# A change to a kernel

A Trainium2 kernel in raw Bass. Each change is traced through the code before it is run; then its result is given, and at the end why.

## The inputs

From the reference program:

~~~python
kernel_name = 'mk_decoder_postln_d1_seqx_r4_c090d8'
~~~

The reference program's inputs, by name, type and shape:

~~~text
x: float32 [4, 512, 512]
ctx_2048: float32 [4, 64, 512]
L0_attn_Wq: float32 [512, 512]
L0_attn_Wk: float32 [512, 512]
L0_attn_Wv: float32 [512, 512]
L0_attn_Wo: float32 [512, 512]
L0_xattn_ln_w: float32 [512]
L0_xattn_ln_b: float32 [512]
L0_xattn_wq: float32 [2048, 512]
L0_xattn_wq_scale: float32 []
L0_xattn_q_in_scale: float32 [512]
L0_xattn_wqx: float32 [2048, 512]
L0_xattn_wqx_scale: float32 []
L0_xattn_qx_in_scale: float32 [512]
L0_xattn_wk: float32 [1024, 512]
L0_xattn_wk_scale: float32 []
L0_xattn_k_in_scale: float32 [512]
L0_xattn_wv: float32 [1024, 512]
L0_xattn_wv_scale: float32 []
L0_xattn_v_in_scale: float32 [512]
L0_xattn_w_kv_x: float32 [2048, 512]
L0_xattn_qln_w: float32 [128]
L0_xattn_qln_b: float32 [128]
L0_xattn_kln_w: float32 [128]
L0_xattn_kln_b: float32 [128]
L0_xattn_qxln_w: float32 [128]
L0_xattn_qxln_b: float32 [128]
L0_xattn_kxln_w: float32 [128]
L0_xattn_kxln_b: float32 [128]
L0_xattn_wproj: float32 [512, 4096]
L0_xattn_proj_w_scale: float32 []
L0_xattn_proj_in_scale: float32 []
L0_xattn_proj_smooth: float32 [4096]
L0_ffn_w_gate_up: float32 [4096, 512]
L0_ffn_w_down: float32 [512, 2048]
~~~

## The kernel

This version passes the check below. Parts that the changes do not touch are left out, as marked.

~~~python
from contextlib import ExitStack
import concourse.bass as bass
from concourse import mybir
F32 = mybir.dt.float32
F16 = mybir.dt.float16
BF16 = mybir.dt.bfloat16
U16 = mybir.dt.uint16
ALU = mybir.AluOpType
ACT = mybir.ActivationFunctionType
AX = mybir.AxisListType
RADD = bass.bass_isa.ReduceOp.add
RMAX = bass.bass_isa.ReduceOp.max
P = 128
NB = 4
S = 512
D = 512
KT = D // P
ST = S // P
NG = 8
SC = 64
# ... lines 21 to 27 left out
Q, QX, K, V = range(4)
WCOL = {Q: (0, 256), QX: (256, 512), K: (512, 640), V: (640, 768)}
# ... lines 30 to 41 left out
    def sync(self):
        self.eng.wait_ge(self.sem, self.base + self.n)
# ... lines 44 to 49 left out
def build(nc, a, out):
    ctx = ExitStack()
    with ctx:
        def sem(name):
            return ctx.enter_context(nc.semaphore(name))
        def sb(stack, name, shape, dt=F32):
            return stack.enter_context(nc.sbuf_tensor(name, shape, dt))
        bank = [ctx.enter_context(nc.psum_tensor(f"bank{i}", [P, 512], F32)) for i in range(8)]
        S0, S1, T0, T1, OB, P0, P1, MB = bank
        SB_, TB_ = [S0, S1], [T0, T1]
        MBh = MB[:, :].bitcast(BF16)
        x1 = sb(ctx, "x1", [P, NB * ST, D])
        identf = sb(ctx, "identf", [P, P])
        identb = sb(ctx, "identb", [P, P], BF16)
        lnc = sb(ctx, "lnc", [P, 2, KT])
        insc = sb(ctx, "insc", [P, 4, KT])
        rinsc = sb(ctx, "rinsc", [P, 4, KT])
        srel = sb(ctx, "srel", [P, 4, KT])
        smax = sb(ctx, "smax", [P, 4])
        smaxp = sb(ctx, "smaxp", [P, 4])
        rsmax = sb(ctx, "rsmax", [P, 4])
        hln = sb(ctx, "hln", [P, 8])
        hlk = sb(ctx, "hlk", [P, 1])
        hlq = sb(ctx, "hlq", [P, 4])
        scal = sb(ctx, "scal", [P, 6])
        gain = sb(ctx, "gain", [P, 6])
        gain2 = sb(ctx, "gain2", [P, 6])
        vgain = sb(ctx, "vgain", [P, 1])
        pscale = sb(ctx, "pscale", [P, 1])
        cst = sb(ctx, "cst", [P, 6, 8])
        CEPS, CPOW = cst[:, 2, 0:6], cst[:, 4, 0:6]
        asum = sb(ctx, "asum", [P, NB, 2])
        asum1 = sb(ctx, "asum1", [P, NB, 2])
        asum2 = sb(ctx, "asum2", [P, 2])
        asum3 = sb(ctx, "asum3", [P, 2])
        wsc = sb(ctx, "wsc", [P, 2])
        winv = sb(ctx, "winv", [P, 2])
        mv = sb(ctx, "mv", [P, ST, 2])
        bnA = sb(ctx, "bnA", [P, ST, 6])
        vE = sb(ctx, "vE", [P, ST])
        rstd = sb(ctx, "rstd", [P, ST])
        yb0 = sb(ctx, "yb0", [P, D], BF16)
        yb = sb(ctx, "yb", [P, D], BF16)
        ymag = sb(ctx, "ymag", [P, D], BF16)
        yck = sb(ctx, "yck", [P, D], BF16)
        ysum = sb(ctx, "ysum", [P, D])
        stageAB = ExitStack()
        XQ = sb(stageAB, "XQ", [P, 4, KT, NB * S], BF16)
        stA = ExitStack()
        Wq, Wk, Wv, Wo = (sb(stA, f"W{c}", [P, KT, D]) for c in "qkvo")
        xT = sb(stA, "xT", [P, 2, KT, S])
        qm = sb(stA, "qm", [P, ST, D])
        kA = sb(stA, "kA", [P, ST, D])
        vT = sb(stA, "vT", [P, KT, S])
        pA = sb(stA, "pA", [P, KT, D])
        xn = sb(stA, "xn", [P, ST, D])
        xL = sb(stA, "xL", [P, KT, S])
# ... lines 107 to 112 left out
        stB = ExitStack()
        wst = sb(stB, "wst", [P, KT, NW])
        wh = sb(stB, "wh", [P, KT, NW], F16)
        wl = sb(stB, "wl", [P, KT, NW], F16)
        wpst = sb(stB, "wpst", [P, 4, D])
        wp = sb(stB, "wp", [P, 4, D], BF16)
        wkx = sb(stB, "wkx", [P, KT, 256])
        cT = sb(stB, "cT", [P, KT, NB * SC])
        rsmn = sb(stB, "rsmn", [P, D])
        rsm = sb(stB, "rsm", [P, D])
        raw = sb(stB, "raw", [P, D])
        nq = sb(stB, "nq", [P, 2, D])
        KV = sb(stB, "KV", [P, 2, ST, 256])
        kn = sb(stB, "kn", [P, ST, P])
        KVX = sb(stB, "KVX", [SC, 2, 256])
        kxn = sb(stB, "kxn", [SC, P])
        qT = sb(stB, "qT", [P, 4, S])
        kT = sb(stB, "kT", [P, S])
        kxT = sb(stB, "kxT", [P, SC])
        pr = sb(stB, "pr", [P, 2, S])
        prT = sb(stB, "prT", [P, 2, 2, ST, P])
        px = sb(stB, "px", [P, 2, ST, SC])
        pxT = sb(stB, "pxT", [SC, 2, ST, P])
        bnB = sb(stB, "bnB", [P, 6, 6])
        mvB = sb(stB, "mvB", [P, 6, 2])
        pad = sb(stB, "pad", [P, 1])
        gvar = sb(stB, "gvar", [P, 2, 6])
        rdev = sb(stB, "rdev", [P, 6])
        nmx = sb(stB, "nmx", [P, ST, 2])
        su = sb(stB, "su", [P, ST, 4])
        ri = sb(stB, "ri", [P, 4])
        xmx = sb(stB, "xmx", [P, 2, ST])
        on = sb(stB, "on", [P, D])
        cq = sb(stB, "cq", [P, 2, D], BF16)
        cqT = sb(stB, "cqT", [P, 4, P], BF16)
        wa = sb(stB, "wa", [P, (W1 + W2)])
        stB.close()
        stageAB.close()
        stC = ExitStack()
        wch = sb(stC, "wch", [P, NCH, F])
        wgu = sb(stC, "wgu", [P, KT, 2 * F], BF16)
        wdn = sb(stC, "wdn", [P, FT, D], BF16)
        y = sb(stC, "y", [P, D])
        xi = sb(stC, "xi", [P, D])
        xib = sb(stC, "xib", [P, D], BF16)
        xiT = sb(stC, "xiT", [P, 2, KT, P], BF16)
        hs = sb(stC, "hs", [P, 2, D])
# ... lines 160 to 173 left out
        names = """small_loaded x_loaded w_loadedq w_loadedk w_loadedv w_loadedo ctx_loaded gain_stored gain_loaded
            wst_loaded wkx_loaded wpst_loaded
            consts_set ident_set insc_ready hlq_ready insc_max smax_ready gain_rows
            dve_own act_own pool_own
            qA_made kA_made sA_made vA_made mA_made yA_made xA_turned
            qA_out kA_out pA_exp vA_out mA_out xA_out
            maxA_ready pA_scaled yA_added varA_ready rstdA_ready xn_ready xq_ready
            scores_made proj_q_made proj_kv_made kvx_made av_made pt_made qt_made kt_made kxt_made
            xs_made pxt_made ct_made out_made
            max_ready exp_done raw_out kv_out kvx_out qt_out kt_out kxt_out ct_out pt_out pxt_out xexp_done
            bn_ready stats_ready nq_ready xs_sub xs_sum norm_done yck_ready cq_ready acc_done
            wh_ready wl_ready wp_ready rsm_ready
# ... lines 186 to 192 left out
        block = ctx.enter_context(nc.Block())
# ... lines 194 to 201 left out
        def _(sp):
            def load_xT(b, slot):
                sp.dma_start(xT[:, slot], a["xT"][b].rearrange("(k p) n -> p k n", p=P)).then_inc(xt_loaded[slot], 16)
            load_xT(0, 0)
            sp.dma_start(Wq[:], ktile(a["Wq"])).then_inc(s["w_loadedq"], 16)
            sp.dma_start(Wk[:], ktile(a["Wk"])).then_inc(s["w_loadedk"], 16)
            sp.dma_start(Wv[:], ktile(a["Wv"])).then_inc(s["w_loadedv"], 16)
            for dst, name in ((lnc[:], "lnc"), (insc[:], "insc"), (hln[:], "hln"), (scal[:], "scal"), (sm8[:], "smooth")):
                sp.dma_start(dst, a[name]).then_inc(s["small_loaded"], 16)
            sp.dma_start(Wo[:], ktile(a["Wo"])).then_inc(s["w_loadedo"], 16)
            for b in range(NB):
                sp.dma_start(x1[:, b * ST:(b + 1) * ST], a["x"][b].rearrange("(t p) n -> p t n", p=P)).then_inc(s["x_loaded"], 16)
            load_xT(1, 1)
            for b in range(2, NB):
                sp.wait_ge(s["vA_made"], ST * (b - 1))
                load_xT(b, b % 2)
# ... lines 218 to 231 stand in the diff
                sp.dma_start(wkx[:], a["wkvx"][g].rearrange("(k p) n -> p k n", p=P)).then_inc(s["wkx_loaded"], 16)
                if not first:
                    sp.wait_ge(s["wp_ready"], g)
                sp.dma_start(wpst[:], a["wproj"][g].rearrange("(k p) n -> p k n", p=P)).then_inc(s["wpst_loaded"], 16)
                if not first:
                    sp.wait_ge(s["rsm_ready"], g)
                sp.dma_start(rsmn[:], scratch[g].partition_broadcast(P)).then_inc(s["gain_loaded"], 16)
            abs1 = a["wgu"].rearrange("(n r) (c w) -> n (r c) w", n=TT, w=W1)
            abs2 = a["wdn"].rearrange("(n r) (c w) -> n (r c) w", n=TT, w=W2)
            def load_abs(n, first=False):
                if not first:
                    sp.wait_ge(s["abs_made"], n)
# ... lines 244 to 249 stand in the diff
                load_group(g, False, False)
                for b in range(NB):
                    load_abs(g * NB + (b - 1))
            load_abs(TT - 1)
            sp.wait_ge(s["proj_kv_made"], 4 * TT)
            for c in range(12):
                if c >= NCH:
                    sp.wait_ge(s["tern_int"], c - NCH + 1)
                dst = wch[:, c % NCH, :]
                if c < 8:
                    src = ktile(a["wgu"])[:, c // 2, (c % 2) * F:(c % 2 + 1) * F]
                else:
                    src = ktile(a["wdn"])[:, (c - 8) * 4:(c - 7) * 4, :]
                    dst = dst.rearrange("p (k n) -> p k n", k=4)
                sp.dma_start(dst, src).then_inc(chunk_loaded[c % NCH], 16)
            ov = out.rearrange("b (t p) n -> (b t) p n", p=P)
            sp.wait_ge(s["yo_ready"], 1)
            sp.dma_start(ov[0], yo[:, 0]).then_inc(out_stored[0], 16)
            sp.wait_ge(s["yo_ready"], 2)
            sp.dma_start(ov[1], yo[:, 1]).then_inc(out_stored[1], 16)
            with sp.Fori(1, NB * ST // 2) as t2:
                for par in range(2):
                    sp.wait_ge(s["yo_ready"], t2 * 2 + (par + 1))
                    sp.dma_start(ov[t2 * 2 + par], yo[:, par]).then_inc(out_stored[par], 16)
            for par in range(2):
                sp.wait_ge(out_stored[par], 16 * NB * ST // 2)
        @block.tensor
        def _(pe):
# ... lines 278 to 282 left out
            def turn_xn(b):
                for k in range(KT):
# ... lines 285 to 287 left out
                    for t in range(ST):
                        ins = nc.tensor.transpose(bank[4 + k][:, t * P:(t + 1) * P], xn[:, t, k * P:(k + 1) * P], identf[:])
                    ins.then_inc(s["xA_turned"], 1)
            def stage_a(b, slot, first):
# ... lines 292 to 306 left out
                for e in range(KT):
                    if not first:
                        pe.wait_ge(s["xA_out"], KT * b + (e + 1 - KT))
# ... lines 310 to 323 left out
            pe.wait_ge(s["ident_set"], 2)
# ... lines 325 to 327 left out
            def proj(n, j, b):
                for c in (Q, QX, K, V):
                    lo, hi = WCOL[c]
                    dst = P0[:, lo:hi] if c in (Q, QX) else P1[:, lo - 512:hi - 512]
                    if c == K:
# ... lines 333 to 339 left out
                    if c == QX:
                        ins.then_inc(s["proj_q_made"], 1)
                ins.then_inc(s["proj_kv_made"], 1)
            def kvx(n, b):
                for k in range(KT):
                    ins = mm(P1[0:SC, 0:256], cT[:, k, b * SC:(b + 1) * SC], wkx[:, k, :], start=(k == 0), stop=(k == KT - 1))
                ins.then_inc(s["kvx_made"], 1)
            def turn_q(n, j):
                pe.wait_ge(s["nq_ready"], 4 * n + j + 1)
                for h in range(4):
                    ins = nc.tensor.transpose(MB[:, h * P:(h + 1) * P], nq[:, j % 2, h * P:(h + 1) * P], identf[:])
                ins.then_inc(s["qt_made"], 1)
            def turn_k(n):
                pe.wait_ge(s["nq_ready"], 4 * n + 4)
                for t in range(ST):
                    ins = nc.tensor.transpose(MB[:, t * P:(t + 1) * P], kn[:, t, :], identf[:])
                ins.then_inc(s["kt_made"], 1)
            def turn_kx(n):
                pe.wait_ge(s["ident_set"], 2)
                pe.wait_ge(s["kt_out"], n + 1)
                nc.tensor.transpose(MB[:, 0:SC], kxn[:, :], identf[0:SC, 0:SC]).then_inc(s["kxt_made"], 1)
            def av(T, st, par, n):
                pe.wait_ge(s["pt_out"], 2 * T + 2)
                pe.wait_ge(s["norm_done"], T) if not (isinstance(T, int) and T == 0) else None
                if st == 0:
                    pe.wait_ge(s["pxt_out"], 2 * n + 2)
                for h in range(2):
                    for t in range(ST):
                        mm(OB[:, h * P:(h + 1) * P], prT[:, st % 2, h, t, :], KV[:, par, t, P:2 * P], start=(t == 0), stop=(t == ST - 1))
                for h in range(2):
                    ins = mm(OB[:, (2 + h) * P:(3 + h) * P], pxT[:, h, st, :], KVX[:, par, P:2 * P], start=True, stop=True)
                ins.then_inc(s["av_made"], 1)
            def turn_c(T, par):
                pe.wait_ge(s["cq_ready"], T + 1)
                for c in range(4):
                    ins = nc.tensor.transpose(MBh[:, c * P:(c + 1) * P], cq[:, par, c * P:(c + 1) * P], identb[:])
                ins.then_inc(s["ct_made"], 1)
            def project_out(T):
                pe.wait_ge(s["ct_out"], T + 1)
                for c in range(4):
                    ins = mm(P0[:, :], cqT[:, c, :], wp[:, c, :], start=(c == 0), stop=(c == 3))
# ... lines 381 to 392 stand in the diff
                proj(0, j, 0)
                if j:
                    if j > 1:
                        pe.wait_ge(s["qt_out"], j - 1)
                    turn_q(0, j - 1)
            pe.wait_ge(s["qt_out"], 3)
            turn_k(0)
            turn_kx(0)
            def pair(g, b, first, last):
                n = 4 * g + b
                nxt = not (last and b == 3)
                for st in range(ST):
                    T = 4 * n + st
                    lead = 4 * b + st if first else 99
                    if st == 0:
                        pe.wait_ge(s["kt_out"], n + 1)
                        pe.wait_ge(s["qt_out"], 4 * n + 3)
                    for h in range(2):
                        if lead >= 1:
                            pe.wait_ge(s["exp_done"], 2 * T + (h - 1))
                        if st == 3 and h == 0:
                            pe.wait_ge(s["qt_out"], 4 * n + 4)
                        mm(SB_[h][:], qT[:, h, st * P:(st + 1) * P], kT[:, :], start=True, stop=True).then_inc(s["scores_made"], 1)
                    def next_proj():
                        if lead >= 3:
                            pe.wait_ge(s["acc_done"], T - 2)
                        pe.wait_ge(s["raw_out"], 4 * n + 4 + st)
# ... lines 420 to 434 stand in the diff
                        if st == 0:
                            pe.wait_ge(s["kxt_out"], n + 1)
                        elif st == 1:
                            pe.wait_ge(s["xs_sub"], n + 1)
                        elif nxt:
                            pe.wait_ge(s["qt_out"], 4 * n + 4 + st - 1)
                        else:
                            pe.wait_ge(s["ct_out"], T - 2)
                        turn_c(T - 2, st % 2)
                    if nxt and st in (1, 2):
                        next_proj()
                    for h in range(2):
                        pe.wait_ge(s["exp_done"], 2 * T + h + 1)
                        if st == 1:
                            pe.wait_ge(s["pxt_out"], 2 * n + h + 1)
                        elif lead >= 1:
                            pe.wait_ge(s["pt_out"], 2 * T + (h - 1))
                        for t in range(ST):
                            ins = nc.tensor.transpose(TB_[h][:, t * P:(t + 1) * P], pr[:, h, t * P:(t + 1) * P], identf[:])
                        ins.then_inc(s["pt_made"], 1)
                        if h == 0 and (st == 0 or nxt):
                            if lead >= 2:
                                pe.wait_ge(s["ct_out"], T - 1)
                            elif st == 0:
                                pe.wait_ge(s["kxt_out"], n + 1)
                            elif st == 1:
                                pe.wait_ge(s["xs_sub"], n + 1)
                            if st == 0:
# ... lines 463 to 471 stand in the diff
                        if b == 0 and st == 2 and not first:
                            pe.wait_ge(s["wp_ready"], g + 1)
                        if lead >= 3 and (st == 0 or not nxt):
                            pe.wait_ge(s["acc_done"], T - 2)
                        pe.wait_ge(s["raw_out"], 4 * n + 4 + (st + 1 if nxt and st else 0))
                        project_out(T - 2)
                    if st == 0:
                        pe.wait_ge(s["qt_out"], 4 * n + 4)
                        pe.wait_ge(s["kxt_out"], n + 1)
                        for h in range(2):
                            for t in range(ST):
                                ins = mm(MB[:, (h * ST + t) * SC:(h * ST + t + 1) * SC], qT[:, 2 + h, t * P:(t + 1) * P], kxT[:, :], start=True, stop=True)
                        ins.then_inc(s["xs_made"], 1)
                        if nxt:
# ... lines 486 to 498 stand in the diff
                pair(0, b, True, False)
            with pe.Fori(1, NG - 1) as g:
                for b in range(NB):
                    pair(g, b, False, False)
            for b in range(NB):
                pair(NG - 1, b, False, True)
            LT = 4 * TT
            pe.wait_ge(s["ct_out"], LT - 2)
            turn_c(LT - 2, 0)
            av(LT - 1, 3, (NB - 1) % 2, TT - 1)
            pe.wait_ge(s["acc_done"], LT - 2)
            project_out(LT - 2)
            turn_c(LT - 1, 1)
            pe.wait_ge(s["acc_done"], LT - 1)
            project_out(LT - 1)
# ... lines 514 to 559 left out
            def two_tiles(t0, first, last):
                for par in range(2):
                    t = t0 + par
                    if not (last and par == 1):
                        gate_up(t + 1, 1 - par, False)
                    down(t, first and par == 0, None if last else par)
# ... lines 566 to 570 left out
        def _(act):
            act_f = nc.scalar.activation
            def copy(dst, src):
                return act_f(dst, src, ACT.Copy)
            def x_out(b):
                for k in range(KT):
                    act.wait_ge(s["xA_turned"], KT * b + k + 1)
                    if b:
                        act.wait_ge(s["xq_ready"], KT * b + (k + 1 - KT))
                    act_f(xL[:, k, :], bank[4 + k][:], ACT.Identity, bias=lnc[:, 1, k:k + 1], scale=lnc[:, 0, k:k + 1]).then_inc(s["xA_out"], 1)
            act.wait_ge(s["small_loaded"], 16 * 5)
            for b in range(NB):
                for i in range(ST):
                    act.wait_ge(s["qA_made"], ST * b + i + 1)
                    copy(qm[:, i, :], bank[i][:]).then_inc(s["qA_out"], 1)
                if b:
                    x_out(b - 1)
                for i in range(ST):
                    act.wait_ge(s["kA_made"], ST * b + i + 1)
                    copy(kA[:, i, :], bank[i][:]).then_inc(s["kA_out"], 1)
                for e in range(KT):
                    act.wait_ge(s["maxA_ready"], KT * b + e + 1)
                    act_f(pA[:, e, :], bank[4 + e][:], ACT.Exp, bias=mxA[:, e:e + 1], scale=0.25, accum_out=suA[:, e:e + 1]).then_inc(s["pA_exp"], 1)
                for f in range(KT):
                    act.wait_ge(s["vA_made"], KT * b + f + 1)
                    copy(vT[:, f, :], bank[f][:]).then_inc(s["vA_out"], 1)
                for f in range(KT):
# ... lines 598 to 611 stand in the diff
                    ins = copy(wp[:, c, :], wpst[:, c, :])
                ins.then_inc(s["wp_ready"], 1)
            def raw_kv(n, j, par):
                act.wait_ge(s["proj_q_made"], 4 * n + j + 1)
                if not (isinstance(n, int) and 4 * n + j == 0):
                    act.wait_ge(s["nq_ready"], 4 * n + j)
                copy(raw[:, :], P0[:, :]).then_inc(s["raw_out"], 1)
                act.wait_ge(s["proj_kv_made"], 4 * n + j + 1)
                copy(KV[:, par, j, :], P1[:, 0:256]).then_inc(s["kv_out"], 1)
            def kvx_out(n, par):
                act.wait_ge(s["kvx_made"], n + 1)
                copy(KVX[:, par, :], P1[0:SC, 0:256]).then_inc(s["kvx_out"], 1)
            def qt_out(n, j):
                act.wait_ge(s["qt_made"], 4 * n + j + 1)
                for c in range(2):
                    ins = act_f(qT[:, 2 * c:2 * c + 2, j * P:(j + 1) * P], MB[:, c * 256:(c + 1) * 256].rearrange("p (h s) -> p h s", h=2),
                                ACT.Identity, scale=hlq[:, 2 * c:2 * c + 1], bias=hlq[:, 2 * c + 1:2 * c + 2])
                ins.then_inc(s["qt_out"], 1)
            def kt_out(n):
                act.wait_ge(s["kt_made"], n + 1)
                act_f(kT[:, :], MB[:, :], ACT.Identity, scale=hlk[:, 0:1], bias=hln[:, 3:4]).then_inc(s["kt_out"], 1)
            def kxt_out(n):
# ... lines 634 to 642 stand in the diff
                if j:
                    qt_out(0, j - 1)
            kt_out(0)
            kxt_out(0)
            rows_proj(0)
            def sum_abs(g, b, n, first):
                act.wait_ge(s["abs_loaded"], 32 * n + 32)
                if b == 0 and not first:
                    act.wait_ge(s["abs_added"], g)
                act_f(wa[:, 0:W1], wa[:, 0:W1], ACT.Abs, accum_out=asum[:, b, 0:1])
                act_f(wa[:, W1:W1 + W2], wa[:, W1:W1 + W2], ACT.Abs, accum_out=asum[:, b, 1:2]).then_inc(s["abs_made"], 1)
            def ct_out(T):
                act.wait_ge(s["ct_made"], T + 1)
                copy(cqT[:, :, :], MBh[:, 0:512].rearrange("p (c s) -> p c s", c=4)).then_inc(s["ct_out"], 1)
            def pair(g, b, first, last):
                n = 4 * g + b
                nxt = not (last and b == 3)
                for st in range(ST):
                    T = 4 * n + st
                    lead = 4 * b + st if first else 99
                    for h in range(2):
                        act.wait_ge(s["max_ready"], 2 * T + h + 1)
                        if lead >= 1:
                            act.wait_ge(s["pt_made"], 2 * T + (h - 1))
# ... lines 667 to 676 stand in the diff
                        raw_kv(n + 1, st, (b + 1) % 2)
                    for h in range(2):
                        act.wait_ge(s["pt_made"], 2 * T + h + 1)
                        if h == 0 and lead >= 2:
                            act.wait_ge(s["av_made"], T - 1)
                        copy(prT[:, st % 2, h].rearrange("p t s -> p (t s)"), TB_[h][:]).then_inc(s["pt_out"], 1)
                        if h == 0:
                            if st == 0:
# ... lines 685 to 708 stand in the diff
                for b in range(NB):
                    pair(g, b, False, False)
            for b in range(NB):
                pair(NG - 1, b, False, True)
            LT = 4 * TT
            ct_out(LT - 2)
            ct_out(LT - 1)
            NT = NB * ST
            def xt_out(t, par):
                act.wait_ge(s["xit_made"], t + 1)
                copy(xiT[:, par, :, :], MBh[:, 0:512].rearrange("p (c s) -> p c s", c=4)).then_inc(s["xit_out"], 1)
            def xi_out(t, par):
                act.wait_ge(s["xi_added"], t + 1)
                if par or not (isinstance(t, int) and t == 0):
                    act.wait_ge(s["xit_made"], t)
                act_f(xib[:], xi[:], ACT.Copy, bias=-INT_ROUND).then_inc(s["xi_made"], 1)
# ... lines 725 to 734 left out
            def h_out(t, first):
                for u in range(2):
# ... lines 737 to 739 left out
                    copy(hT[:, 8 * u:8 * u + 8, :], bank[4 + u][:, :].bitcast(BF16).rearrange("p (c s) -> p c s", c=8)).then_inc(s["ht_out"], 1)
# ... lines 741 to 749 left out
            def two_tiles(t0, first, last):
                for par in range(2):
                    t = t0 + par
                    f = first and par == 0
                    more = not (last and par == 1)
                    for j in range(4):
                        hb_out(t, j, f)
                    for j in range(4):
                        if more:
                            silu(t + 1, 1 - par, j)
                        if j == 2 and not last:
                            xi_out(t + 2, par)
                    h_out(t, f)
                    if not last:
# ... lines 764 to 769 left out
        def _(dve):
# ... lines 771 to 798 left out
            ins.then_inc(s["insc_ready"], 1)
            for slot, c in ((0, Q), (1, Q), (2, QX), (3, QX), (4, K)):
                own.do(v.tensor_tensor(gain[:, slot:slot + 1], scal[:, c:c + 1], smax[:, c:c + 1], ALU.mult))
            own.do(v.memset(gain[:, 5:6], 1.0))
            own.do(v.tensor_tensor(vgain[:], scal[:, V:V + 1], smax[:, V:V + 1], ALU.mult))
# ... lines 804 to 812 left out
            def quant_x(b, k):
                dve.wait_ge(s["xA_out"], KT * b + k + 1)
                for c in range(4):
                    fp8_round(xL[:, k, :], rinsc[:, c, k:k + 1], XQ[:, c, k, b * S:(b + 1) * S],
                              s["xq_ready"] if c == 3 else None)
# ... lines 818 to 833 left out
            for b in range(NB):
                if b:
                    quant_x(b - 1, 0)
                    quant_x(b - 1, 1)
                for e in range(KT):
                    dve.wait_ge(s["sA_made"], KT * b + e + 1)
                    own.do(v.tensor_reduce(riA[:, e:e + 1], bank[4 + e][:], AX.X, ALU.max))
                    own.sync()
                    v.tensor_scalar(mxA[:, e:e + 1], riA[:, e:e + 1], -0.25, None, ALU.mult).then_inc(s["maxA_ready"], 1)
                for e in range(KT):
                    dve.wait_ge(s["pA_exp"], KT * b + e + 1)
                    own.do(v.reciprocal(riA[:, e:e + 1], suA[:, e:e + 1]))
                    own.sync()
                    v.tensor_scalar(pA[:, e, :], pA[:, e, :], riA[:, e:e + 1], None, ALU.mult).then_inc(s["pA_scaled"], 1)
                if b:
                    quant_x(b - 1, 2)
                    quant_x(b - 1, 3)
                for i in range(ST):
                    dve.wait_ge(s["yA_made"], ST * b + i + 1)
                    v.tensor_tensor(x1[:, b * ST + i, :], bank[i][:], x1[:, b * ST + i, :], ALU.add).then_inc(s["yA_added"], 1)
                dve.wait_ge(s["yA_added"], ST * b + ST)
# ... lines 855 to 870 stand in the diff
                    v.bn_stats(bnB[:, h, :], raw[:, h * P:(h + 1) * P])
                dve.wait_ge(s["kv_out"], 4 * n + j + 1)
                ins = v.bn_stats(bnB[:, 4, :], KV[:, par, j, 0:P])
                if j == 0:
                    dve.wait_ge(s["kvx_out"], n + 1)
                    ins = v.bn_stats(bnB[0:SC, 5, :], KVX[:, par, 0:P])
                own.do(ins)
                own.sync()
                v.memset(pad[:], 0.0)
                for h in range(6 if j == 0 else 5):
                    rows = SC if h == 5 else P
                    ins = v.bn_aggr(mvB[0:rows, h, :], bnB[0:rows, h, :])
                ins.then_inc(s["bn_ready"], 1)
            def head_norm(n, j, par):
                dve.wait_ge(s["stats_ready"], 4 * n + j + 1)
                if j == 0:
                    v.tensor_scalar(kxn[:, :], KVX[:, par, 0:P], mvB[0:SC, 5, 0:1], rdev[0:SC, 5:6], ALU.subtract, ALU.mult)
                v.tensor_scalar(kn[:, j, :], KV[:, par, j, 0:P], mvB[:, 4, 0:1], rdev[:, 4:5], ALU.subtract, ALU.mult)
                for h in range(4):
                    ins = v.tensor_scalar(nq[:, j % 2, h * P:(h + 1) * P], raw[:, h * P:(h + 1) * P], mvB[:, h, 0:1], rdev[:, h:h + 1],
                                          ALU.subtract, ALU.mult)
                ins.then_inc(s["nq_ready"], 1)
# ... lines 893 to 900 left out
                dve.wait_ge(s["norm_done"], T + 1)
                if later:
                    dve.wait_ge(s["cq_ready"], T)
                own.do(v.tensor_scalar(yb[:], on[:], FP8_MAX, -FP8_MAX, ALU.min, ALU.max))
                own.sync()
                own.do(v.tensor_scalar(ymag[:].bitcast(U16), yb[:].bitcast(U16), 0x7F80, None, ALU.bitwise_and))
                own.sync()
                v.tensor_scalar(yck[:], ymag[:], FP8_TINY, FP8_ROUND, ALU.max, ALU.mult).then_inc(s["yck_ready"], 1)
            def accumulate(T, slot):
                dve.wait_ge(s["out_made"], T + 1)
                v.scalar_tensor_tensor(out=x1[:, slot, :], in0=P0[:, :], scalar=pscale[:, 0:1], in1=x1[:, slot, :],
                                       op0=ALU.mult, op1=ALU.add).then_inc(s["acc_done"], 1)
            def take_gains(g):
                dve.wait_ge(s["gain_loaded"], 16 * g + 16)
                v.tensor_copy(rsm[:], rsmn[:]).then_inc(s["rsm_ready"], 1)
            dve.wait_ge(s["yA_made"], ST * NB)
# ... lines 917 to 928 stand in the diff
                for st in range(ST):
                    T = 4 * n + st
                    lead = 4 * b + st if first else 99
                    if lead >= 3 and st != 1:
                        accumulate(T - 3, (4 * b + st - 3) % 16)
                    for h in range(2):
                        dve.wait_ge(s["scores_made"], 2 * T + h + 1)
                        v.tensor_reduce(nmx[:, st, h:h + 1], SB_[h][:], AX.X, ALU.max, negate=True).then_inc(s["max_ready"], 1)
                    if nxt and 1 <= st:
                        head_norm(n + 1, st - 1, (b + 1) % 2)
                    if nxt and st == 3:
                        head_stats(n + 1, 3, (b + 1) % 2)
                        head_norm(n + 1, 3, (b + 1) % 2)
                    if lead >= 1:
                        attention_rows(T - 1, (st - 1) % 4, lead > 1)
                    if nxt and st in (1, 2):
                        head_stats(n + 1, st, (b + 1) % 2)
                    if b == 0 and st == 0 and not first:
                        dve.wait_ge(s["norm_done"], T)
# ... lines 948 to 953 stand in the diff
                        own.sync()
                        v.tensor_tensor(px[:].rearrange("p h t s -> p (h t) s"), MB[:, :].rearrange("p (u s) -> p u s", s=SC),
                                        xmx[:].rearrange("p h t -> p (h t)").unsqueeze(2).to_broadcast([P, 2 * ST, SC]),
# ... lines 957 to 970 stand in the diff
                own.enter(g - 1, PER_GROUP)
                for b in range(NB):
                    pair(g, b, False, False)
            own.leave(NG - 2)
            for b in range(NB):
                pair(NG - 1, b, False, True)
            LT = 4 * TT
            dve.wait_ge(s["abs_added"], NG)
            v.tensor_reduce(asum2[:], asum1[:].rearrange("p b w -> p w b"), AX.X, ALU.add).then_inc(s["abs_ready"], 1)
            accumulate(LT - 3, 13)
            attention_rows(LT - 1, 3)
            accumulate(LT - 2, 14)
            dve.wait_ge(s["absum_ready"], 1)
            own.do(v.tensor_scalar(wsc[:, 0:1], asum3[:, 0:1], 1.0 / (2 * F * D), EPS, ALU.mult, ALU.max))
            own.do(v.tensor_scalar(wsc[:, 1:2], asum3[:, 1:2], 1.0 / (F * D), EPS, ALU.mult, ALU.max))
# ... lines 986 to 1064 left out
            def two_tiles(turn, first, last):
                for par in range(2):
# ... lines 1067 to 1069 left out
                    more = not (last and par == 1)
# ... lines 1071 to 1075 left out
                    for j in range(4):
                        if more:
                            h_make(t + 1, 1 - par, j)
                        if j == 1 and not last:
# ... lines 1080 to 1083 left out
                    if not last and not (isinstance(t, int) and t + 3 >= NT):
# ... lines 1085 to 1097 left out
        def _(pool):
            g = nc.gpsimd
            own = Chain(pool, s["pool_own"])
            for m in (identf, identb):
                own.do(g.memset(m[:], 0.0))
            own.sync()
            for m in (identf, identb):
                g.affine_select(out=m[:], in_=m[:], compare_op=ALU.not_equal, fill=1.0, base=0, pattern=[[-1, P]],
                                channel_multiplier=1).then_inc(s["ident_set"], 1)
# ... lines 1107 to 1117 left out
            def deviations(tile):
                pool.wait_ge(s["bn_ready"], tile + 1)
                own.do(g.tensor_tensor(gvar[:, 0, :], mvB[:, :, 1], gain2[:], ALU.mult))
                own.sync()
                own.do(g.tensor_tensor(gvar[:, 1, :], gvar[:, 0, :], CEPS, ALU.add))
                own.sync()
                g.tensor_tensor(rdev[:], gvar[:, 1, :], CPOW, ALU.pow).then_inc(s["stats_ready"], 1)
# ... lines 1125 to 1129 left out
            def pair(gr, b, first, last):
                n = 4 * gr + b
                nxt = not (last and b == 3)
                for st in range(ST):
                    T = 4 * n + st
                    if nxt and st == 3:
# ... lines 1136 to 1138 left out
                    if nxt and st < 3:
# ... lines 1140 to 1176 left out
def layout(i):
# ... lines 1178 to 1187 left out
    return {
        "x": np.asarray(i["x"]),
        "xT": np.asarray(i["x"]).transpose(0, 2, 1),
        "ctxT": np.asarray(i["ctx_2048"]).reshape(NB * SC, D).T,
# ... lines 1192 to 1216 left out
~~~

## The check

Each version is built for the chip and then run in the instruction-level simulator with its race detector on. The run must end, and the outputs must be finite and agree with the reference within bounds. A version can fail by a data race, a semaphore race, a deadlock, NaN or inf, wrong values, a read of memory that it has not written, or a refusal by the build. The simulator fills memory that was never written with NaN and refuses most reads of bytes that still belong to an earlier tile.

## Change 1, to the kernel above

~~~diff
--- before.py
+++ after.py
@@ -218,14 +218,11 @@
             sp.wait_ge(s["gain_rows"], 1)
             sp.dma_start(scratch, rs8[:]).then_inc(s["gain_stored"], 16)
             sp.wait_ge(s["yA_made"], ST * NB)
-            sp.wait_ge(s["xA_out"], KT * NB)
-            sp.wait_ge(s["xq_ready"], KT * NB)
             sp.wait_ge(s["gain_stored"], 16)
             sp.dma_start(cT[:], ktile(a["ctxT"])).then_inc(s["ctx_loaded"], 16)
             def load_group(g, first, last):
                 if not first:
-                    sp.wait_ge(s["wl_ready"], g)
-                    sp.wait_ge(s["wh_ready"], g)
+                    sp.wait_ge(s["wl_ready"], 4 * g)
                 sp.dma_start(wst[:], a["wcat"][g].rearrange("(k p) n -> p k n", p=P)).then_inc(s["wst_loaded"], 16)
                 if not first:
                     sp.wait_ge(s["kvx_made"], NB * g)
@@ -244,6 +241,7 @@
                 sp.dma_start(wa[:, 0:W1], abs1[n]).then_inc(s["abs_loaded"], 16)
                 sp.dma_start(wa[:, W1:W1 + W2], abs2[n]).then_inc(s["abs_loaded"], 16)
             load_group(0, True, False)
+            sp.wait_ge(s["xq_ready"], KT * NB)
             for n in range(3):
                 load_abs(n, n == 0)
             with sp.Fori(1, NG) as g:
@@ -381,12 +379,11 @@
                 ins.then_inc(s["out_made"], 1)
             pe.wait_ge(s["xA_out"], KT * NB)
             pe.wait_ge(s["yA_added"], ST * NB)
-            pe.wait_ge(s["xq_ready"], KT * NB)
+            pe.wait_ge(s["xq_ready"], KT * (NB - 1))
             pe.wait_ge(s["ctx_loaded"], 16)
             pe.wait_ge(s["wkx_loaded"], 16)
             kvx(0, 0)
-            pe.wait_ge(s["wh_ready"], 1)
-            pe.wait_ge(s["wl_ready"], 1)
+            pe.wait_ge(s["wl_ready"], 4)
             for j in range(4):
                 if j:
                     pe.wait_ge(s["raw_out"], j)
@@ -420,15 +417,6 @@
                         proj(n + 1, st, (b + 1) % 4)
                     if nxt and st == 3:
                         next_proj()
-                    if st == 1:
-                        for h in range(2):
-                            pe.wait_ge(s["ident_set"], 2)
-                            if h == 0:
-                                pe.wait_ge(s["xexp_done"], n + 1)
-                            pe.wait_ge(s["pt_out"], 2 * T + (h - 1))
-                            for t in range(ST):
-                                ins = nc.tensor.transpose(TB_[h][0:SC, t * P:(t + 1) * P], px[:, h, t, :], identf[:])
-                            ins.then_inc(s["pxt_made"], 1)
                     if lead >= 1:
                         av(T - 1, (st - 1) % 4, (b if st else b - 1) % 2, n)
                     if lead >= 2:
@@ -463,9 +451,9 @@
                                 turn_q(n, 3)
                             else:
                                 turn_q(n + 1, st - 1)
-                            if st == 3:
-                                pe.wait_ge(s["qt_out"], 4 * n + 4 + 3)
-                                turn_k(n + 1)
+                        if h == 1 and st == 3 and nxt:
+                            pe.wait_ge(s["qt_out"], 4 * n + 4 + 3)
+                            turn_k(n + 1)
                     if lead >= 2:
                         if first and lead == 2:
                             pe.wait_ge(s["wp_ready"], 1)
@@ -486,13 +474,19 @@
                             pe.wait_ge(s["kv_out"], 4 * n + 4)
                             if b == 3:
                                 pe.wait_ge(s["wkx_loaded"], 16 * g + 32)
-                                pe.wait_ge(s["wh_ready"], g + 2)
-                                pe.wait_ge(s["wl_ready"], g + 2)
+                                pe.wait_ge(s["wl_ready"], 4 * g + 8)
                             kvx(n + 1, (b + 1) % 4)
                             if lead >= 2:
                                 pe.wait_ge(s["acc_done"], T - 1)
                             pe.wait_ge(s["raw_out"], 4 * n + 4)
                             proj(n + 1, 0, (b + 1) % 4)
+                        for h in range(2):
+                            pe.wait_ge(s["ident_set"], 2)
+                            pe.wait_ge(s["xexp_done"], n + 1)
+                            pe.wait_ge(s["pt_out"], 2 * T + h + 1)
+                            for t in range(ST):
+                                ins = nc.tensor.transpose(TB_[h][0:SC, t * P:(t + 1) * P], px[:, h, t, :], identf[:])
+                            ins.then_inc(s["pxt_made"], 1)
                     if st == 3 and nxt:
                         turn_kx(n + 1)
             for b in range(NB):
@@ -598,14 +592,13 @@
                     act.wait_ge(s["mA_made"], KT * b + f + 1)
                     copy(qm[:, f, :], bank[4 + f][:]).then_inc(s["mA_out"], 1)
             x_out(NB - 1)
-            def split_high(g):
+            def split_high(g, parts):
                 act.wait_ge(s["wst_loaded"], 16 * g + 16)
-                act.wait_ge(s["insc_ready"], 1)
-                for c in (Q, QX, K, V):
+                for c in parts:
                     lo, hi = WCOL[c]
                     for k in range(KT):
                         ins = act_f(wh[:, k, lo:hi], wst[:, k, lo:hi], ACT.Copy, scale=srel[:, c, k:k + 1])
-                ins.then_inc(s["wh_ready"], 1)
+                    ins.then_inc(s["wh_ready"], 1)
             def rows_proj(g):
                 act.wait_ge(s["wpst_loaded"], 16 * g + 16)
                 for c in range(4):
@@ -634,9 +627,9 @@
                 act.wait_ge(s["kxt_made"], n + 1)
                 act_f(kxT[:, :], MB[:, 0:SC], ACT.Identity, scale=hln[:, 6:7], bias=hln[:, 7:8]).then_inc(s["kxt_out"], 1)
             act.wait_ge(s["yA_made"], ST * NB)
-            act.wait_ge(s["xq_ready"], KT * NB)
             act.wait_ge(s["hlq_ready"], 1)
-            split_high(0)
+            act.wait_ge(s["insc_ready"], 1)
+            split_high(0, (K, V, Q, QX))
             kvx_out(0, 0)
             for j in range(4):
                 raw_kv(0, j, 0)
@@ -667,10 +660,8 @@
                         act_f(pr[:, h, :], SB_[h][:], ACT.Exp, bias=nmx[:, st, h:h + 1], accum_out=su[:, st, h:h + 1]).then_inc(s["exp_done"], 1)
                     if nxt and st == 3:
                         raw_kv(n + 1, st, (b + 1) % 2)
-                    if st == 1:
-                        for h in range(2):
-                            act.wait_ge(s["pxt_made"], 2 * n + h + 1)
-                            copy(pxT[:, h].rearrange("p t s -> p (t s)"), TB_[h][0:SC, :]).then_inc(s["pxt_out"], 1)
+                        if b == 2 and not last:
+                            split_high(g + 1, (K, V))
                     if lead >= 2:
                         ct_out(T - 2)
                     if nxt and st in (1, 2):
@@ -685,24 +676,26 @@
                                 qt_out(n, 3)
                             elif nxt:
                                 qt_out(n + 1, st - 1)
-                            if st == 3 and nxt:
-                                kt_out(n + 1)
+                        if h == 1 and st == 3 and nxt:
+                            kt_out(n + 1)
                     if st == 2:
                         sum_abs(g, b, n, first)
                     if b == 0 and st == 1 and not first:
                         act.wait_ge(s["out_made"], T - 1)
                         rows_proj(g)
+                    if st == 0 and b == 3 and not last:
+                        split_high(g + 1, (Q, QX))
                     if st == 0:
                         act.wait_ge(s["xs_sub"], n + 1)
                         act_f(px[:, :, :, :], px[:, :, :, :], ACT.Exp).then_inc(s["xexp_done"], 1)
                         if nxt:
                             kvx_out(n + 1, (b + 1) % 2)
                             raw_kv(n + 1, 0, (b + 1) % 2)
+                        for h in range(2):
+                            act.wait_ge(s["pxt_made"], 2 * n + h + 1)
+                            copy(pxT[:, h].rearrange("p t s -> p (t s)"), TB_[h][0:SC, :]).then_inc(s["pxt_out"], 1)
                     if st == 3 and nxt:
                         kxt_out(n + 1)
-                    if st == 3 and b == 2 and not last:
-                        act.wait_ge(s["proj_kv_made"], 4 * n + 8)
-                        split_high(g + 1)
             for b in range(NB):
                 pair(0, b, True, False)
             with act.Fori(1, NG - 1) as g:
@@ -855,16 +848,14 @@
                 ln_rows(lambda t: x1[:, b * ST + t, :], lambda t: x1[:, b * ST + t, :], None, False, 2 * b + 1)
                 own.sync()
                 ln_rows(lambda t: x1[:, b * ST + t, :], lambda t: xn[:, t, :], s["xn_ready"], True, 2 * b + 2)
-            for k in range(KT):
-                quant_x(NB - 1, k)
-            def split_low(g):
-                dve.wait_ge(s["wh_ready"], g + 1)
-                for c in (Q, QX, K, V):
+            def split_low(g, parts):
+                for c in parts:
                     lo, hi = WCOL[c]
+                    dve.wait_ge(s["wh_ready"], 4 * g + {K: 1, V: 2, Q: 3, QX: 4}[c])
                     for k in range(KT):
                         ins = v.scalar_tensor_tensor(out=wl[:, k, lo:hi], in0=wst[:, k, lo:hi], scalar=srel[:, c, k:k + 1],
                                                      in1=wh[:, k, lo:hi], op0=ALU.mult, op1=ALU.subtract)
-                ins.then_inc(s["wl_ready"], 1)
+                    ins.then_inc(s["wl_ready"], 1)
             def head_stats(n, j, par):
                 dve.wait_ge(s["raw_out"], 4 * n + j + 1)
                 for h in range(4):
@@ -917,12 +908,14 @@
             dve.wait_ge(s["wh_ready"], 1)
             own.do(v.memset(mvB[:], 0.0))
             own.sync()
-            split_low(0)
+            split_low(0, (K, V, Q, QX))
+            for j in range(4):
+                quant_x(NB - 1, j)
+                head_stats(0, j, 0)
+                head_norm(0, j, 0)
+            own.sync()
             take_gains(0)
             dve.wait_ge(s["rsm_ready"], 1)
-            for j in range(4):
-                head_stats(0, j, 0)
-                head_norm(0, j, 0)
             def pair(g, b, first, last):
                 n = 4 * g + b
                 nxt = not (last and b == 3)
@@ -948,6 +941,8 @@
                         take_gains(g)
                         dve.wait_ge(s["rsm_ready"], g + 1)
                     if st == 0:
+                        if b == 3 and not last:
+                            split_low(g + 1, (Q,))
                         dve.wait_ge(s["xs_made"], n + 1)
                         xs = MB[:, :].rearrange("p (h t s) -> p h t s", h=2, t=ST)
                         own.do(v.tensor_reduce(xmx[:, :, :], xs, AX.X, ALU.max))
@@ -957,14 +952,15 @@
                                         ALU.subtract).then_inc(s["xs_sub"], 1)
                         if lead >= 2:
                             accumulate(T - 2, (4 * b - 2) % 16)
+                        if b == 3 and not last:
+                            split_low(g + 1, (QX,))
                         if nxt:
                             head_stats(n + 1, 0, (b + 1) % 2)
                         dve.wait_ge(s["xexp_done"], n + 1)
                         v.tensor_reduce(su[:, :, 2:4].rearrange("p t h -> p h t"), px[:, :, :, :], AX.X, ALU.add).then_inc(s["xs_sum"], 1)
                         dve.wait_ge(s["xs_sum"], n + 1)
                     if st == 3 and b == 2 and not last:
-                        dve.wait_ge(s["proj_kv_made"], 4 * n + 8)
-                        split_low(g + 1)
+                        split_low(g + 1, (K, V))
             for b in range(NB):
                 pair(0, b, True, False)
             with dve.Fori(1, NG - 1) as g:
~~~

### Trace

1. Hunks in order.
- SP: drops its waits on `xA_out` and `xq_ready` before the `cT` load. `load_group` waits `wl_ready` 4g instead of g for both. `xq_ready` 16 now sits before the `load_abs` calls into `wa`.
- PE prologue: `xq_ready` 16 becomes 12; `wl_ready` 4 stands in for `wh_ready`/`wl_ready` 1.
- PE pair: the `px` transposes into T0/T1 move from st 1 to the end of st 0. `turn_k` moves to h 1. The weight wait is 4g+8.
- ACT: `split_high` takes parts and increments per part; the prologue loses `xq_ready`. The `pxT` copies move to st 0, `kt_out` to h 1. K, V are split at b 2 st 3, and Q, QX at b 3 st 0.
- DVE: `quant_x(NB-1, k)` leaves its place before `split_low` and is interleaved with `head_stats`/`head_norm`. `split_low` goes by parts; `take_gains(0)` moves later.

2. Weight counters. `split_high` adds one per part in the order K, V, Q, QX. `split_low` waits `4 * g + {K: 1, V: 2, Q: 3, QX: 4}[c]`. For g=0 these are 1..4; for g=1, 5..8. K and V come first (b 2 st 3), Q and QX later (b 3 st 0), on both engines. PE's `4 * g + 8` at b 3 equals 4(g+1)+4, and SP's 4g says group g-1 is split. The counts agree.

3. Is `wh` overwritten while the old group's projection reads it? At b=2, st=3, ACT runs `raw_kv(n + 1, st, ...)` first, which waits `proj_kv_made` 4(n+1)+3+1 = 4n+8, the group's last projection. DVE's `head_stats(n + 1, 3, ...)` waits `kv_out` for that tile before `split_low(g + 1, (K, V))`. The removed explicit waits are covered by these lines.

4. Can the b 3, st 0 split lock up? DVE waits `wh_ready` 4(g+1)+3 before its `xs` reduction. ACT issues `split_high(g + 1, (Q, QX))` before waiting `xs_sub`, needing only `wst_loaded` 16(g+1)+16. SP issues that load first in its loop, on `wl_ready` alone and the preceding loads. PE needs `wl_ready` 4g+8 before `kvx`; DVE gives QX before `head_stats(n + 1, 0, ...)`. No cycle shows.

5. T0/T1 at st 0. The `px` transposes wait `pt_out` 2T+h+1, so the `prT` copies have left the bank, and `xexp_done` n+1. At st 1 the `pr` transposes wait `pxt_out` 2n+h+1. `av` at st 0 of the next unit reads the old `pxT`; the new copy follows `pxt_made`, which PE issues after that `av`, and matmuls complete in program order. PE's `turn_k` at h 1 still has `qt_out` 4n+7 ahead of it. These places hold.

6. Removed `xq_ready` waits: what did they protect? `xL` belongs to `stA`, while `wst`…`wa` belong to `stB`, both opened above `XQ`. Lines 107 to 112 are left out; the printed pattern (`stB.close()` then `stC`) and the old waits indicate that `stA` is closed there and `stB` begins at the same base. The offsets decide which `stB` tensor lies on `xL`.

`stA` bytes per partition: four weights 4×8192 = 32768; `xT` 16384 → 49152; `qm` 57344; `kA` 65536; `vT` 73728; `pA` 81920; `xn` 90112; `xL` 90112..98304.

7. `stB` bytes, with NW = 768 as `WCOL` ends there (its definition is left out): `wst` 12288; `wh` 18432; `wl` 24576; `wpst` 32768; `wp` 36864; `wkx` 40960; `cT` 45056; `rsmn` 47104; `rsm` 49152; `raw` 51200; `nq` 55296; `KV` 63488; `kn` 65536; `KVX` 67584; `kxn` 68096; `qT` 76288; `kT` 78336; `kxT` 78592; `pr` 82688; `prT` 90880; `px` 92928; `pxT` 97024; `bnB` 97024..97168; then `mvB`, `pad`, `gvar`, `rdev`.

So `raw`, `nq`, `KV`, `KVX`, `kT` lie on `qm`, `kA`, `vT`, `pA`, which are finished by `yA_made` 16. `bnB`, `mvB`, `pad`, `gvar`, `rdev` lie inside `xL`.

8. Place inside `xL`: k=3 begins at 90112+6144 = 96256. `bnB` starts 768 bytes in, which is column 192; 144 bytes reach column 228. `mvB` follows it, up to alignment. `pad`, `gvar` and `rdev` come just after, up to alignment. Padding of these small tensors does not take them past 98304.

9. Order on DVE, by hand. `dve.wait_ge(s["wh_ready"], 1)`, then `own.do(v.memset(mvB[:], 0.0))`: the columns of `xL[:, 3, :]` under `mvB` become 0. ACT runs `x_out(NB - 1)` before `split_high(0, ...)`, so xL was already complete and is not rewritten. Then j=0: `quant_x(3, 0)` reads columns of k=0 only; `head_stats(0, 0, 0)` writes `bnB`, `pad`, `mvB`; Pool writes `gvar`, `rdev`. j=1 and j=2 repeat. At j=3, `quant_x(NB - 1, 3)` reads all of `xL[:, 3, :]`, whose columns from 192 now hold statistics of raw heads. It rounds them into `XQ[:, c, 3, 3*512 + 192 ...]` for all four c.

10. Is it flagged as a race first? The reader and most writers are on DVE. `head_norm(0, 2, 0)` waits `stats_ready` 3 before `quant_x(3, 3)`, so Pool's writes of units 0 to 2 are ordered before it; Pool's unit 3 waits for `bn_ready` 4, after it. ACT's `xL` writes precede `wh_ready`. Every overlap is ordered; the bytes are simply those of another tensor.

11. Do these values become NaN? The bytes are initialised: `mvB` is zeroed, `bn_stats` outputs are finite, and `rdev` is a power of a variance plus `CEPS`. The values pass through the fp8 rounding, so finite results are expected. About 50 or more token columns of batch 3 have 128 of 512 channels replaced, in every group's Q, K and V projections. Those tokens' own queries and values go wrong, and all batch 3 rows attend to them.

12. Remaining place: `sp.wait_ge(s["xq_ready"], KT * NB)` stands before the `load_abs` calls into `wa`, beyond 98304. It does nothing for `bnB` and `mvB`. PE reads batch 3 of `XQ` only after later DVE signals, so that order holds.

13. Weighing. Counters, banks and the split waits close. The certain fault on every schedule, given the reconstructed offsets, is that `mvB`/`bnB` overwrite the last k tile of `xL` before `quant_x(NB - 1, 3)` reads it. No engine order is missing, so no race is expected; finite wrong activations of batch 3 are the forecast. A refusal for reading another tensor's bytes is the second possibility. The left-out allocation lines keep some doubt.

Verdict before the run: it gives wrong values (chance of passing: 25 in 100).

### Result

The version read memory that it had not written, or went out of bounds.

~~~text
RuntimeError: Attempt to read data for sbuf tensor xL (id: 51) accessed memory that's potentially conflicting with
  - bnB (line 56, 
~~~

## Trying a fix

Step 9 found this. The message's `xL` (id 51) is read by `quant_x(NB - 1, 3)`; `bnB` (line 56, then cut) was written by the interleaved `head_stats`. All four quantisations must finish before `mvB` and `bnB` are written; ordering them needs no new space.

~~~diff
--- before.py
+++ after.py
@@ -907,9 +907,11 @@
             dve.wait_ge(s["yA_made"], ST * NB)
             dve.wait_ge(s["wh_ready"], 1)
+            split_low(0, (K, V, Q, QX))
+            for k in range(KT):
+                quant_x(NB - 1, k)
+            dve.wait_ge(s["xq_ready"], KT * NB)
             own.do(v.memset(mvB[:], 0.0))
             own.sync()
-            split_low(0, (K, V, Q, QX))
             for j in range(4):
-                quant_x(NB - 1, j)
                 head_stats(0, j, 0)
                 head_norm(0, j, 0)
~~~

`split_low` still precedes the last quantisation, so PE can project batch 0 at `xq_ready` 12. The wait for 16 puts every `xL` read before `mvB`, `bnB` and Pool's `gvar` and `rdev`. DVE has issued all 16 increments by then, and ACT gave `xA_out` earlier, so no deadlock follows. The left-out `fp8_round` and allocations, and a race among the moved `px` transposes, remain the risks; passing is more likely. Chance of passing: 77 in 100.

The patched version passed the check.

The run confirms that the refusal is gone once the four `quant_x` calls end before `mvB` is set; the patched version was not run on a chip. The patch cures the fault. That k = 3 was the slice refused rests on left-out lines and was not shown; the patch holds for any slice. "All four quantisations must finish" is stricter than the trace's sums: slices 0 to 2 end at 96256, below `bnB` at 97024, so by them only `quant_x(NB - 1, 3)` had to come before those writes. The patch gives up interleaving batch 3's quantisation with the first heads, but keeps it behind `split_low(0, (K, V, Q, QX))`. Whether the added `xq_ready` wait was needed was not tested alone.

## Why change 1 failed

The deciding rule comes from the check: most reads of bytes that another tensor has since taken are refused, whatever they hold and however well the accesses are ordered.

Before the change, the loop `quant_x(NB - 1, k)` ran ahead of the memset of `mvB` and of every `head_stats`. ACT's wait for all of `xq_ready` before `split_high(0)` also held back `wh_ready`, for which DVE waits before that memset.

A chip would be harmed too (not run): by the code, statistics would be quantised as batch 3 activations.

The trace in hindsight. Steps 7 to 9 found the fault. Step 10 is right that no order is missing, but it stops at "the bytes are simply those of another tensor" without asking whether the simulator permits such a read. The error is in step 11, which expects finite results, and in step 13, which ranks finite wrong values first and a refusal second. Both assumed that the simulator would let the read proceed. The refusal comes at the read, before any output is compared, so it had to outrank wrong values.

Step 7 names the tensors that matter here, but by its own sums `prT`, `px` and `pxT` also reach into `xL`; they are first written inside `pair`, after the last `quant_x`. Step 12 places `wa` beyond 98304 without a sum; the listed shapes put its start near 102556, so the claim holds. The patched version passed with the other hunks of the change in place, so they hold no second fault that this check finds.

To carry over. When a change delays the last reads of a tensor from a closed allocation stack, or moves writes of the next stack ahead of them, add up which tensors of the next stack lie on its bytes and whether any is written first. If one is, forecast, for most such reads, the checker's refusal of that read ahead of the wrong values it would cause.
